# A change to a kernel

A Trainium2 kernel in raw Bass. Each change is traced through the code before it is run; then its result is given, and at the end why.

## The inputs

The reference program's inputs, by name, type and shape:

~~~text
x: float32 [32, 256, 384]
adj: bool [32, 256, 256]
L0_gnn_Wq: float32 [384, 384]
L0_gnn_bq: float32 [384]
L0_gnn_Wk: float32 [384, 384]
L0_gnn_bk: float32 [384]
L0_gnn_Wv: float32 [384, 384]
L0_gnn_bv: float32 [384]
L0_gnn_Wf: float32 [384, 384]
L0_gnn_bf: float32 [384]
L1_gnn_W: float32 [12, 384, 32]
L1_gnn_b: float32 [32]
L1_gnn_w_src: float32 [12, 32, 1]
L1_gnn_w_dst: float32 [12, 32, 1]
L1_gnn_H_w: float32 [384, 384]
L1_gnn_H_b: float32 [384]
~~~

## The kernel

This version passes the check below. Parts that the changes do not touch are left out, as marked.

~~~python
import concourse.bass as bass
from concourse import mybir
F32 = mybir.dt.float32
F32R = mybir.dt.float32r
BF16 = mybir.dt.bfloat16
U8 = mybir.dt.uint8
ALU = mybir.AluOpType
ACT = mybir.ActivationFunctionType
AX = mybir.AxisListType
P = 128
GRAPHS, NODES, H = 32, 256, 384
PAIRS = GRAPHS // 2
T = 2 * NODES // P
W = T * P
KC = H // P
NH, HD = 6, 64
AH, OD = 12, 32
E1 = OD + 1
UNITS = 2 * NH
SLOTS = 10
# ... lines 21 to 27 stand in the diff
SHIFT = 40.0
# ... lines 29 to 33 left out
        self.sem, self.per = nc.alloc_semaphore(name), per
    def upto(self, p, k):
        return p * self.per + k
def due(p, k):
    return not isinstance(p, int) or p > 0 or (p == 0 and k > 0)
class Chain:
    def __init__(self, nc, name):
        self.sem, self.per, self.count = nc.alloc_semaphore(name), None, 0
# ... lines 42 to 46 left out
    def link(self, eng, ins, p):
        self.count += 1
        ins.then_inc(self.sem, 1)
        eng.wait_ge(self.sem, (0 if isinstance(p, int) and p == 0 else p * self.per) + self.count)
def _banks():
    layer0 = [("A", c) for c in range(KC)] + PROJECTIONS + [("E", c) for c in range(KC)]
    for s in range(UNITS + 2):
        layer0 += [("S", s)] * (s < UNITS) + [("PT", s - 2)] * (s >= 2)
# ... lines 55 to 62 stand in the diff
    uses, totals = {}, []
    for lot in (layer0, layer1):
        last, count = {}, 0
# ... lines 66 to 75 left out
def graph_layers(nc, x, adj, adjT, Wq, Wk, Wv, Wf, W1, HwT, bq, bk, bv, bf, gb, w_src, w_dst, Hb, out):
# ... lines 77 to 82 left out
    w_names = ("Wq", "Wk", "Wv", "Wf", "W1", "Hw")
    w_dram = (Wq, Wk, Wv, Wf, W1, HwT)
    w_hi = {n: sb(n + "_hi", [P, KC, H], F32R) for n in w_names}
    w_lo = {n: sb(n + "_lo", [P, KC, H], F32R) for n in w_names}
    bf_b, Hb_b = sb("bf_b", [P, H]), sb("Hb_b", [P, H])
    wsrc_b, wdst_b, gb_b = sb("wsrc_b", [P, H]), sb("wdst_b", [P, H]), sb("gb_b", [P, OD])
    bq_c, bq8_c, bk_c, bv_c = sb("bq_c", [P, KC]), sb("bq8_c", [P, KC]), sb("bk_c", [P, KC]), sb("bv_c", [P, KC])
# ... lines 90 to 100 left out
    probs = sb("probs", [P, 4, 2, NODES])
    probsT = sb("probsT", [P, 2, 2, NODES])
    nmax, rsum, rinv = sb("nmax", [P, 4, 2]), sb("rsum", [P, 4, 2]), sb("rinv", [P, 4, 2])
# ... lines 104 to 107 left out
    hr, hy = sb("hr", [P, T, H]), sb("hy", [P, T, H])
    h1 = sb("h1", [P, T, AH, OD])
    gl = sb("gl", [P, T, H])
# ... lines 111 to 119 left out
    a_neg = sb("a_neg", [P, T, AH])
# ... lines 121 to 127 stand in the diff
    dinv = sb("dinv", [P, 2, NH])
    e_sb = sb("e_sb", [P, 2, H])
# ... lines 130 to 132 left out
    ctx = bank[3]
# ... lines 134 to 140 stand in the diff
    stat_done, rstd_done, ln1_done = sig("stat_done", 1), sig("rstd_done", 1), sig("ln1_done", T)
    xb_done, mask_done = sig("xb_done", 1), sig("mask_done", 1)
    hi_done, lo_done = sig("hi_done", KC), sig("lo_done", KC)
# ... lines 144 to 150 stand in the diff
    hr_done, hy_done = sig("hr_done", T), sig("hy_done", T)
    hi2_done, lo2_done = sig("hi2_done", KC), sig("lo2_done", KC)
    th_done, h1_done, gl_done, gate_done = sig("th_done", T), sig("h1_done", T), sig("gl_done", T), sig("gate_done", T)
# ... lines 154 to 160 left out
    e1_done, elu_done, w1_done, out_done, stored = (sig("e1_done", T), sig("elu_done", T), sig("w1_done", T),
# ... lines 162 to 164 left out
    chain_a2, chain_d2 = Chain(nc, "chain_a2"), Chain(nc, "chain_d2")
    def bank_of(name, k):
        return bank[USES[name, k][0]]
    def filled(name, k):
        return USES[name, k][1] + 1
# ... lines 170 to 176 left out
    def before(p, name, k):
        b, _, earlier = USES[name, k]
        if earlier[1:] == ("pair before",):
            what = ("acc", 0) if b in (6, 7) else earlier[0]
# ... lines 181 to 184 left out
    def used_before(p, name, k):
        signal, count, pair = before(p, name, k)
        return due(pair, count)
    def reader_done(p, name, k):
        signal, count, pair = before(p, name, k)
        return signal.sem, signal.upto(pair, count)
# ... lines 191 to 197 left out
    def sync_body(sp, pn, p0, p1, p2):
        if pn is not None:
            if due(pn - 1, 1):
                sp.wait_ge(ln1_done.sem, ln1_done.upto(pn - 1, T))
                settle(sp)
                sp.wait_ge(xb_done.sem, xb_done.upto(pn - 1, 1))
                settle(sp)
            sp.dma_start(x_sb[:, :, :], x_v[pn, :, :, :]).then_inc(x_in.sem, 16)
            if due(pn - 1, 1):
                sp.wait_ge(mask_done.sem, mask_done.upto(pn - 1, 1))
                settle(sp)
            sp.dma_start(adj_u[:, :, :], adj_v[pn, :, :, :]).then_inc(adj_in.sem, 16)
        if p2 is not None:
            for g in range(2):
# ... lines 212 to 218 stand in the diff
                settle(sp)
                sp.wait_ge(adjN_done.sem, adjN_done.upto(p0 - 1, 1))
                settle(sp)
            sp.dma_start(adjT_u[:, :, :], adjT_v[p0, :, :, :]).then_inc(adjT_in.sem, 16)
# ... lines 223 to 228 left out
    def project(o, name, t, c):
        return chunk_product(o[:, 0:H], c, hT_hi[:, c, seg(t)], hT_lo[:, c, seg(t)], w_hi[name][:, c, :], w_lo[name][:, c, :])
    def tensor_body(pe, p0, p1, p2):
        def s_rows(n, p):
            g, head = gat(n)
            if used_before(p, "SR", n):
                pe.wait_ge(*reader_done(p, "SR", n))
            o = bank_of("SR", n)
            for k in range(2):
                last = nc.tensor.matmul(o[:, k * NODES:(k + 1) * NODES], sel[:, head + k, :],
                                        sT[:, g * NODES:(g + 1) * NODES], start=True, stop=True)
            last.then_inc(use1.sem, 1)
        def gather(n, p):
            g, head = gat(n)
            first = head - head % NH
            if n == 0:
                pe.wait_ge(adjT_done.sem, adjT_done.upto(p, 1))
                pe.wait_ge(gl_done.sem, gl_done.upto(p, T))
                pe.wait_ge(h1_done.sem, h1_done.upto(p, T))
            elif n % 3 == 0:
                pe.wait_ge(acc_out.sem, acc_out.upto(p, 2 * (n // 3)))
            if n % 6 == 0:
                pe.wait_ge(x2_done.sem, x2_done.upto(p, 2 * g + 2))
            if n % 3 == 0:
                for i in range(2):
                    for j in range(2):
                        for part in range(3):
                            nc.tensor.matmul(acc[i][:, NH * E1:2 * NH * E1], adj_p[:, 2 * g + j, seg(i)],
                                             X[:, 2 * g + j, part, 1, first:first + NH, :],
                                             start=j == 0 and part == 0, stop=False, skip_group_check=True)
            pe.wait_ge(m_done.sem, m_done.upto(p, n + 1))
            for k in range(2):
                col = (head + k) % NH
                for i in range(2):
                    o = acc[i][:, 0:2 * NH * E1].rearrange("p (r h e) -> p r h e", r=2, h=NH)[:, :, col, :]
                    for j in range(2):
                        for part in range(3):
                            last = nc.tensor.matmul(o, Mp[:, n % 2, k, j, seg(i)], X[:, 2 * g + j, part, :, head + k, :],
                                                    start=False, stop=False, skip_group_check=True)
            last.then_inc(mm_done.sem, 1)
        def scores(n):
            c, g, side, head = unit(n)
            rows = slice(side * HD, (side + 1) * HD)
            if used_before(p0, "S", n):
                pe.wait_ge(*reader_done(p0, "S", n))
            o = bank_of("S", n)
            if n == 0:
                pe.wait_ge(q_done.sem, q_done.upto(p0, KC))
                pe.wait_ge(k_done.sem, k_done.upto(p0, KC))
# ... lines 278 to 284 left out
        def probs_T(n):
            if used_before(p0, "PT", n):
# ... lines 287 to 293 stand in the diff
            last.then_inc(use0.sem, 1)
        def context(n):
            c, g, side, head = unit(n)
            pe.wait_ge(pt_done.sem, pt_done.upto(p0, n + 1))
            if n == 0:
                pe.wait_ge(v_done.sem, v_done.upto(p0, T))
            if n == 0 and due(p0 - 1, KC):
                pe.wait_ge(clo_done.sem, clo_done.upto(p0 - 1, KC))
            if n % 4 == 0 and c > 0:
                pe.wait_ge(clo_done.sem, clo_done.upto(p0, c))
            for k in range(2):
                last = nc.tensor.matmul(ctx[side * HD:(side + 1) * HD, g * NODES:(g + 1) * NODES],
# ... lines 306 to 311 stand in the diff
                    pe.wait_ge(*reader_done(p0, "A", c))
                o = bank_of("A", c)
                for t in range(T):
                    if c == 0:
                        pe.wait_ge(ln1_done.sem, ln1_done.upto(p0, t + 1))
# ... lines 317 to 323 stand in the diff
            if p2 is not None and n + 1 < UNITS:
                s_rows(n + 1, p2)
            if p0 is not None:
                what, k = PROJECTIONS[slot]
                if used_before(p0, what, k):
                    pe.wait_ge(*reader_done(p0, what, k))
                o = bank_of(what, k)
                for c in range(KC):
                    if slot == 0:
# ... lines 333 to 341 left out
        if p1 is not None:
            for c in range(KC):
                if p0 is not None:
                    pe.wait_ge(*reader_done(p0, "E", c))
# ... lines 346 to 350 left out
                last.then_inc(e_filled.sem, 1)
# ... lines 352 to 370 stand in the diff
                settle(pe)
                o_b = bank_of("sT", 0)[:, :].bitcast(BF16)
                for t in range(T):
                    last = nc.tensor.transpose(o_b[0:3 * AH, seg(t)], s_parts[:, t, :], ident_b[:, :])
# ... lines 375 to 397 stand in the diff
                output(t, [KC - 1]).then_inc(use0.sem, 1)
            for t in range(3, T):
                pe.wait_ge(*reader_done(p0, "D", t))
                output(t, range(KC)).then_inc(use0.sem, 1)
    def vector_body(dve, pn, p0, p1, p2):
# ... lines 403 to 413 left out
        def neighbours(n, p):
            g, head = gat(n)
            dve.wait_ge(use1.sem, use1.upto(p, filled("SR", n)))
            if n >= 2:
                dve.wait_ge(mm_done.sem, mm_done.upto(p, n - 1))
            elif due(p - 1, UNITS):
                dve.wait_ge(mm_done.sem, mm_done.upto(p - 1, UNITS))
            o = bank_of("SR", n)
            for k in range(2):
                for j in range(2):
                    t = 2 * g + j
                    last = nc.vector.scalar_tensor_tensor(
                        Mp[:, n % 2, k, j, :], o[:, k * NODES:(k + 1) * NODES], d_neg[:, t, head + k:head + k + 1],
                        adj_n[:, t, :], ALU.is_ge, ALU.mult)
            last.then_inc(m_done.sem, 1)
        def acc_leave(q, p):
            g, hf = q // 2, q % 2
            heads = slice(hf * NH, (hf + 1) * NH)
            dve.wait_ge(mm_done.sem, mm_done.upto(p, 3 * q + 3))
            if q > 0:
                dve.wait_ge(f_done.sem, f_done.upto(p, 2 * q))
            elif due(p - 1, 2 * T):
                dve.wait_ge(f_done.sem, f_done.upto(p - 1, 2 * T))
            for i in range(2):
                t = 2 * g + i
                left, right = acc[i][:, 0:NH * E1], acc[i][:, NH * E1:2 * NH * E1]
                nc.vector.tensor_tensor(part1[:, i, :, :], left.rearrange("p (h e) -> p h e", h=NH),
                                        a_neg[:, t, heads].unsqueeze(2).broadcast_to([P, NH, E1]), ALU.mult)
                nc.vector.tensor_tensor(part2[:, i, :, :], right.rearrange("p (h e) -> p h e", h=NH),
                                        e_out[:, t, 1, heads].unsqueeze(2).broadcast_to([P, NH, E1]),
                                        ALU.mult).then_inc(acc_out.sem, 1)
        def divide(q, p, chain):
            g, hf = q // 2, q % 2
            heads = slice(hf * NH, (hf + 1) * NH)
            for i in range(2):
                dve.wait_ge(num_done.sem, num_done.upto(p, 2 * q + i + 1))
                last = nc.vector.reciprocal(dinv[:, i, :], part1[:, i, :, OD])
            chain.link(dve, last, p)
            for i in range(2):
                nc.vector.tensor_tensor(h1[:, 2 * g + i, heads, :], part1[:, i, :, 0:OD],
                                        dinv[:, i, :].unsqueeze(2).broadcast_to([P, NH, OD]),
                                        ALU.mult).then_inc(f_done.sem, 1)
        def elu(t):
            dve.wait_ge(e1_done.sem, e1_done.upto(p2, t + 1))
            v = h1[:, t, :, :].rearrange("p h e -> p (h e)")
            nc.vector.scalar_tensor_tensor(v, e_sb[:, t % 2, :], -1.0, v, ALU.add, ALU.max).then_inc(elu_done.sem, 1)
        def mix(tiles):
            for t in tiles:
                dve.wait_ge(w1_done.sem, w1_done.upto(p2, t + 1))
                dve.wait_ge(gate_done.sem, gate_done.upto(p2, t + 1))
                v = h1[:, t, :, :].rearrange("p h e -> p (h e)")
                last = nc.vector.scalar_tensor_tensor(v, gl[:, t, :], 1.0, v, ALU.add, ALU.mult)
# ... lines 466 to 472 stand in the diff
            nc.vector.scalar_tensor_tensor(cT_lo[:, c, :], ctx[:, :], bv_c[:, c:c + 1], cT_hi[:, c, :].bitcast(F32),
                                           ALU.add, ALU.subtract).then_inc(clo_done.sem, 1)
        if p0 is not None:
            for c in range(KC):
                dve.wait_ge(use0.sem, use0.upto(p0, filled("A", c)))
# ... lines 478 to 480 left out
                                               ALU.max, ALU.subtract).then_inc(lo_done.sem, 1)
# ... lines 482 to 489 stand in the diff
                dve.wait_ge(y_done.sem, y_done.upto(p1, T))
# ... lines 491 to 493 left out
                settle(dve)
# ... lines 495 to 505 stand in the diff
                if p0 is not None:
                    dve.wait_ge(use0.sem, use0.upto(p0, filled("A", KC - 1)))
                for t in range(T):
                    nc.vector.tensor_scalar(hn[:, t, :], y[:, t, :], mv2[:, t, 0:1], rstd2[:, t:t + 1],
# ... lines 510 to 517 stand in the diff
                o = bank_of("E", c)
# ... lines 519 to 543 stand in the diff
                nc.vector.tensor_reduce(sd[:, t, :], tw[:, t % 2, :, :], AX.X, ALU.add).then_inc(sd_done.sem, 1)
            if pn is not None and s == 0:
                dve.wait_ge(x_in.sem, x_in.upto(pn, 16))
# ... lines 547 to 553 left out
            if p1 is not None and s == 2:
                dve.wait_ge(adjT_in.sem, adjT_in.upto(p1, 16))
                nc.vector.tensor_scalar(adj_n[:, :, :], adjT_u[:, :, :], -1.0, None, ALU.mult).then_inc(adjN_done.sem, 1)
            if pn is not None and s == 3:
                dve.wait_ge(stat_done.sem, stat_done.upto(pn, 1))
# ... lines 559 to 567 left out
            if p1 is not None and s == 4:
# ... lines 569 to 576 left out
                nc.vector.tensor_scalar(d_neg[:, :, :], d_of, -1.0, None, ALU.mult).then_inc(dneg_done.sem, 1)
            if p1 is not None and s == 5:
# ... lines 579 to 584 left out
                nc.vector.scalar_tensor_tensor(e_in[:, :, 1, :], u_sb[:, :, :], LEAK, m_sb[:, :, :], ALU.mult, ALU.subtract)
                nc.vector.tensor_tensor(e_in[:, :, 2, :].rearrange(by_graph, c=2), d4, D4, ALU.subtract).then_inc(ein_done.sem, 1)
# ... lines 587 to 594 stand in the diff
                nc.vector.tensor_tensor(G[:, t % 2, 0, :, 0:OD], h1[:, t, :, :],
# ... lines 596 to 608 stand in the diff
                                        X[:, t, 0, :, :, :].rearrange(flat), ALU.subtract).then_inc(r_done.sem, 1)
            if p1 is not None and s == FIRST + 5:
# ... lines 611 to 617 stand in the diff
                    dve.wait_ge(xb_done.sem, xb_done.upto(p0, 1))
                if t == 0 and due(p0 - 1, T):
                    dve.wait_ge(hy_done.sem, hy_done.upto(p0 - 1, T))
                nc.vector.tensor_tensor(y[:, t, :], o[:, 0:H], xb[:, t, :], ALU.add).then_inc(y_done.sem, 1)
    def scalar_body(act, p0, p1, p2):
# ... lines 623 to 626 left out
        def context_high(c):
            act.wait_ge(pv_done.sem, pv_done.upto(p0, 4 * c + 4))
            nc.scalar.activation(cT_hi[:, c, :], ctx[:, :], ACT.Identity, bias=bv_c[:, c:c + 1]).then_inc(chi_done.sem, 1)
        if p0 is not None:
            for c in range(KC):
                act.wait_ge(use0.sem, use0.upto(p0, filled("A", c)))
                o = bank_of("A", c)
                nc.scalar.activation(hT_hi[:, c, :], o[:, :], ACT.Relu).then_inc(hi_done.sem, 1)
        for slot in range(SLOTS + 1):
            if p0 is not None and 0 <= slot - 1 < SLOTS:
                what, k = PROJECTIONS[slot - 1]
                act.wait_ge(use0.sem, use0.upto(p0, filled(what, k)))
                o = bank_of(what, k)
                if what == "Q":
                    nc.scalar.activation(qT[:, k, :], o[:, :], ACT.Identity, bias=bq8_c[:, k:k + 1],
                                         scale=float(HD) ** -0.5).then_inc(q_done.sem, 1)
                elif what == "K":
# ... lines 644 to 650 stand in the diff
                    if t >= 2:
                        act.wait_ge(elu_done.sem, elu_done.upto(p2, t - 1))
                    elif due(p2 - 1, T):
# ... lines 654 to 656 left out
                for t in tiles:
                    nc.scalar.activation(e_sb[:, t % 2, :], e_sb[:, t % 2, :], ACT.Exp, scale=-1.0).then_inc(e1_done.sem, 1)
        if p1 is not None:
            for c in range(KC):
                act.wait_ge(e_filled.sem, e_filled.upto(p1, c + 1))
# ... lines 662 to 673 stand in the diff
                if s >= 4:
                    act.wait_ge(use0.sem, use0.upto(p0, filled("PT", s - 4)))
                elif due(p0 - 1, 1):
                    act.wait_ge(use0.sem, use0.upto(p0 - 1, filled("PT", UNITS - 1)))
                for q in range(2):
# ... lines 679 to 686 stand in the diff
                if s == 0 and due(p1 - 1, T):
                    act.wait_ge(elu_done.sem, elu_done.upto(p1 - 1, T))
# ... lines 689 to 696 stand in the diff
                act.wait_ge(use0.sem, use0.upto(p0, filled("PT", n)))
                o = bank_of("PT", n)
                if n >= 2:
                    act.wait_ge(pv_done.sem, pv_done.upto(p0, n - 1))
                elif due(p0 - 1, UNITS):
# ... lines 702 to 715 stand in the diff
                act.wait_ge(adjT_in.sem, adjT_in.upto(p1, 16))
                if due(p1 - 1, UNITS):
                    act.wait_ge(mm_done.sem, mm_done.upto(p1 - 1, UNITS))
                nc.scalar.activation(adj_p[:, :, :], adjT_u[:, :, :], ACT.Copy).then_inc(adjT_done.sem, 1)
            if p1 is not None and s == 5:
                act.wait_ge(ein_done.sem, ein_done.upto(p1, 1))
# ... lines 722 to 739 stand in the diff
        if p0 is not None:
            context_high(KC - 1)
    def gpsimd_body(pool, pn, p0, p1, p2):
# ... lines 743 to 747 left out
        def sum_parts(q, p):
            for i in range(2):
                pool.wait_ge(acc_out.sem, acc_out.upto(p, 2 * q + i + 1))
                nc.gpsimd.tensor_tensor(part1[:, i, :, :].rearrange(flat), part1[:, i, :, :].rearrange(flat),
                                        part2[:, i, :, :].rearrange(flat), ALU.add).then_inc(num_done.sem, 1)
        def add_bias(g, p):
            for t in (2 * g, 2 * g + 1):
                pool.wait_ge(f_done.sem, f_done.upto(p, 4 * g + 2 + t % 2 + 1))
# ... lines 756 to 765 stand in the diff
                    pool.wait_ge(use0.sem, use0.upto(p0 - 1, filled("S", UNITS - 1)))
                settle(pool)
                nc.gpsimd.tensor_scalar(mask[:, :, :], adj_u[:, :, :], -MASKED, MASKED, ALU.mult, ALU.add).then_inc(mask_done.sem, 1)
            if p1 is not None and slot == 1:
                pool.wait_ge(stat2_done.sem, stat2_done.upto(p1, 1))
# ... lines 771 to 778 stand in the diff
            if p0 is not None and slot == 2:
                if due(p0 - 1, T):
# ... lines 781 to 785 left out
        for s in range(STEPS):
            if pn is not None and s == 1:
                pool.wait_ge(stat_done.sem, stat_done.upto(pn, 1))
# ... lines 789 to 791 left out
            if p1 is not None and s < T:
# ... lines 793 to 799 left out
                nc.gpsimd.tensor_tensor(tw[:, s % 2, AH:2 * AH, :].rearrange(flat), th_f,
                                        wdst_b[:, :], ALU.mult).then_inc(tw_done.sem, 1)
            if p1 is not None and s == 4:
# ... lines 803 to 828 stand in the diff
        @block.sync
# ... lines 830 to 844 stand in the diff
            with sp.Fori(3, PAIRS - 1) as i:
                sync_body(sp, i + 1, i, i - 1, i - 2)
            sync_body(sp, None, PAIRS - 1, PAIRS - 2, PAIRS - 3)
            sync_body(sp, None, None, PAIRS - 1, PAIRS - 2)
            sync_body(sp, None, None, None, PAIRS - 1)
            for g in range(2):
                sp.wait_ge(stored[g].sem, stored[g].upto(PAIRS, 0))
        @block.tensor
        def _(pe):
            pe.wait_ge(consts.sem, 6)
            pe.wait_ge(w_lo_done.sem, len(w_names))
            tensor_body(pe, 0, None, None)
            tensor_body(pe, 1, 0, None)
            tensor_body(pe, 2, 1, 0)
            with pe.Fori(3, PAIRS) as i:
                tensor_body(pe, i, i - 1, i - 2)
            tensor_body(pe, None, PAIRS - 1, PAIRS - 2)
            tensor_body(pe, None, None, PAIRS - 1)
        @block.vector
# ... lines 864 to 876 stand in the diff
            with dve.Fori(3, PAIRS - 1) as i:
                vector_body(dve, i + 1, i, i - 1, i - 2)
            vector_body(dve, None, PAIRS - 1, PAIRS - 2, PAIRS - 3)
            vector_body(dve, None, None, PAIRS - 1, PAIRS - 2)
            vector_body(dve, None, None, None, PAIRS - 1)
# ... lines 882 to 889 stand in the diff
            scalar_body(act, 1, 0, None)
            scalar_body(act, 2, 1, 0)
# ... lines 892 to 896 left out
        def _(pool):
# ... lines 898 to 907 left out
            for j in range(3):
                nc.gpsimd.affine_select(out=sel[:, :, :], in_=sel[:, :, :], compare_op=ALU.not_equal, fill=1.0,
                                        base=-AH * j, pattern=[[-1, AH], [0, P]], channel_multiplier=1).then_inc(set_up, 1)
                pool.wait_ge(set_up, 7 + j)
            pool.wait_ge(rows_in.sem, 16 * 8)
            pool.nop().then_inc(consts.sem, 1)
            pool.nop().then_inc(consts.sem, 2)
            gpsimd_body(pool, 0, None, None, None)
            gpsimd_body(pool, 1, 0, None, None)
            gpsimd_body(pool, 2, 1, 0, None)
# ... lines 918 to 948 left out
~~~

## The check

Each version is built for the chip and then run in the instruction-level simulator with its race detector on. The run must end, and the outputs must be finite and agree with the reference within bounds. A version can fail by a data race, a semaphore race, a deadlock, NaN or inf, wrong values, a read of memory that it has not written, or a refusal by the build. The simulator fills memory that was never written with NaN and refuses most reads of bytes that still belong to an earlier tile. The race detector takes semaphore waits and drains, with what follows from them, as order. Queue order serves between TensorE's matmuls and transposes, except in the row-tile case below; on another engine it does not order a compute instruction's write after an earlier compute instruction's read, whatever the distance. It also counts as data races, when nothing orders them, two engines on one PSUM bank and 32-partition quadrant, reads included; two matmuls from different row tiles of one tiling mode into one bank and quadrant; and two Pool instructions in which different Q7 cores both read or both write the same 16 partitions, the cores being counted from each operand's start partition. A wait on an engine's compute instruction covers its earlier compute instructions. Most reads of SBUF or PSUM bytes last written under another tensor's name are refused, padding included.

## Change 1, to the kernel above

~~~diff
--- before.py
+++ after.py
@@ -21,7 +21,9 @@
 PROJECTIONS = [("Q", c) for c in range(KC)] + [("K", c) for c in range(KC)] + [("V", t) for t in range(T)]
 STEPS = UNITS + 3
 FIRST = 9
-EARLY = 5
+EARLY = 6
+GATE = 3
+FACTORS = (6, 7, 9, 11)
 EPS = 1e-5
 MASKED = -9000000000000000.0
 LEAK = 0.2
@@ -55,8 +57,8 @@
     layer0 += [("D", t) for t in range(T)]
     layer0 = [(x, n % 3) for n, x in enumerate(layer0)]
     layer1 = []
-    for t in range(T):
-        layer1 += [("h", t), ("gate", t)]
+    for s in range(GATE + T):
+        layer1 += [("h", s)] * (s < T) + [("gate", s - GATE)] * (s >= GATE)
     layer1 += [("sT", 0)]
     layer1 = [(x, 4 + n % 4) for n, x in enumerate(layer1)]
     layer1 += [(("SR", n), 4 + (n + 1) % 2) for n in range(UNITS)]
@@ -121,7 +123,8 @@
     G = sb("G", [P, 2, 2, AH, E1])
     g_flat = G[:, :, :, :, :].rearrange("p s r h e -> p (s r h e)")
     tw = g_flat[:, 0:4 * H].rearrange("p (s h e) -> p s h e", s=2, e=OD)
-    stage = g_flat[:, 0:KC * H].rearrange("p (c n) -> p c n", c=KC)
+    stage = [y[:, 0:KC, :], hr[:, 0:KC, :], hy[:, 0:KC, :], gl[:, 0:KC, :], h1[:, 0:KC, :, :].rearrange("p c h e -> p c (h e)"),
+             g_flat[:, 0:KC * H].rearrange("p (c n) -> p c n", c=KC)]
     X = sb("X", [P, T, 3, 2, AH, E1], BF16)
     Mp = sb("Mp", [P, 2, 2, 2, NODES], BF16)
     part1, part2 = sb("part1", [P, 2, NH, E1]), sb("part2", [P, 2, NH, E1])
@@ -134,7 +137,8 @@
     acc = [bank[6], bank[7]]
     def sig(name, per):
         return Signal(nc, name, per)
-    w_in, w_hi_done, w_lo_done = sig("w_in", 0), sig("w_hi_done", 0), sig("w_lo_done", 0)
+    w_in = [sig("w_in_" + n, 0) for n in w_names]
+    w_hi_done, w_lo_done = sig("w_hi_done", 0), sig("w_lo_done", 0)
     rows_in, consts = sig("rows_in", 0), sig("consts", 0)
     x_in, adj_in, adjT_in = sig("x_in", 16), sig("adj_in", 16), sig("adjT_in", 16)
     use0, use1 = sig("use0", USES0), sig("use1", USES1)
@@ -144,7 +148,8 @@
     e_filled = sig("e_filled", KC)
     q_done, k_done, v_done = sig("q_done", KC), sig("k_done", KC), sig("v_done", T)
     max_done, exp_done, rinv_done = sig("max_done", UNITS), sig("exp_done", 2 * UNITS), sig("rinv_done", UNITS)
-    pn_done, pt_done, pv_done = sig("pn_done", 2 * UNITS), sig("pt_done", UNITS), sig("pv_done", UNITS)
+    pn0_done, pn1_done = sig("pn0_done", UNITS), sig("pn1_done", UNITS)
+    pt_done, pv_done = sig("pt_done", UNITS), sig("pv_done", UNITS)
     chi_done, clo_done, y_done = sig("chi_done", KC), sig("clo_done", KC), sig("y_done", T)
     adjT_done, adjN_done = sig("adjT_done", 1), sig("adjN_done", 1)
     stat2_done, rstd2_done, ln2_done = sig("stat2_done", 1), sig("rstd2_done", 1), sig("ln2_done", T)
@@ -212,7 +217,7 @@
                 sp.wait_ge(out_done.sem, out_done.upto(p2, 2 * g + 2))
                 settle(sp)
                 sp.dma_start(out_v[p2, :, 2 * g:2 * g + 2, :],
-                             h1[:, 2 * g:2 * g + 2, :, :].rearrange("p t h e -> p t (h e)")).then_inc(stored[g].sem, 16)
+                             hy[:, 2 * g:2 * g + 2, :]).then_inc(stored[g].sem, 16)
         if p0 is not None:
             if due(p0 - 1, 2):
                 sp.wait_ge(adjT_done.sem, adjT_done.upto(p0 - 1, 1))
@@ -287,7 +292,8 @@
                 pe.wait_ge(*reader_done(p0, "PT", n))
             o = bank_of("PT", n)
             for q in range(2):
-                pe.wait_ge(pn_done.sem, pn_done.upto(p0, 2 * n + q + 1))
+                pn = (pn0_done, pn1_done)[q]
+                pe.wait_ge(pn.sem, pn.upto(p0, n + 1))
                 for k in range(2):
                     last = nc.tensor.transpose(o[:, k * NODES + q * P:k * NODES + (q + 1) * P],
                                                probs[:, n % 4, q, seg(k)], ident[:, :])
@@ -306,6 +312,8 @@
                                         v_sb[:, 2 * g + k, head * HD:(head + 1) * HD], probsT[:, n % 2, k, :],
                                         start=k == 0, stop=k == 1)
             last.then_inc(pv_done.sem, 1)
+        if p2 is not None:
+            s_rows(EARLY + 1, p2)
         if p0 is not None:
             for c in range(KC):
                 if used_before(p0, "A", c):
@@ -317,7 +325,6 @@
                     last = nc.tensor.transpose(o[:, seg(t)], hn[:, t, seg(c)], ident[:, :])
                 last.then_inc(use0.sem, 1)
         if p2 is not None:
-            s_rows(EARLY + 1, p2)
             gather(EARLY, p2)
         for slot in range(SLOTS):
             n = EARLY + 1 + slot
@@ -352,19 +359,19 @@
         for s in range(STEPS):
             if p0 is not None and s < UNITS:
                 scores(s)
-            if p1 is not None and s < T:
-                for what, name in (("h", "W1"), ("gate", "Hw")):
-                    if used_before(p1, what, s):
-                        pe.wait_ge(*reader_done(p1, what, s))
+            for what, name, t in (("h", "W1", s), ("gate", "Hw", s - GATE)):
+                if p1 is not None and 0 <= t < T:
+                    if used_before(p1, what, t):
+                        pe.wait_ge(*reader_done(p1, what, t))
                     for c in range(KC):
-                        if s == 0 and what == "h":
+                        if s == 0:
                             pe.wait_ge(hi2_done.sem, hi2_done.upto(p1, c + 1))
                             pe.wait_ge(lo2_done.sem, lo2_done.upto(p1, c + 1))
-                        last = project(bank_of(what, s), name, s, c)
+                        last = project(bank_of(what, t), name, t, c)
                     last.then_inc(use1.sem, 1)
             if p0 is not None and 0 <= s - 2 < UNITS:
                 probs_T(s - 2)
-            if p1 is not None and s == FIRST - 1:
+            if p1 is not None and s == FIRST - 2:
                 if used_before(p1, "sT", 0):
                     pe.wait_ge(*reader_done(p1, "sT", 0))
                 pe.wait_ge(parts_done.sem, parts_done.upto(p1, 1))
@@ -375,23 +382,28 @@
                 last.then_inc(use1.sem, 1)
             if p1 is not None and s == FIRST:
                 pe.wait_ge(sT_done.sem, sT_done.upto(p1, 1))
-            if p1 is not None and 0 <= s - FIRST <= EARLY:
+            if p1 is not None and 0 <= s - FIRST < EARLY:
                 s_rows(s - FIRST, p1)
             if p0 is not None and 0 <= s - 3 < UNITS:
                 context(s - 3)
-            if p1 is not None and 0 <= s - FIRST - 1 < EARLY:
+            if p1 is not None and 0 <= s - FIRST - 1 < EARLY - 1:
                 gather(s - FIRST - 1, p1)
+        def output(t, chunks):
+            for c in chunks:
+                last = project(bank_of("D", t), "Wf", t, c)
+            return last
+        if p1 is not None:
+            s_rows(EARLY, p1)
         if p0 is not None:
-            def output(t, chunks):
-                for c in chunks:
-                    last = project(bank_of("D", t), "Wf", t, c)
-                return last
             pe.wait_ge(chi_done.sem, chi_done.upto(p0, KC - 1))
             pe.wait_ge(clo_done.sem, clo_done.upto(p0, KC - 1))
             for t in range(3):
                 if used_before(p0, "D", t):
                     pe.wait_ge(*reader_done(p0, "D", t))
                 output(t, range(KC - 1))
+        if p1 is not None:
+            gather(EARLY - 1, p1)
+        if p0 is not None:
             pe.wait_ge(chi_done.sem, chi_done.upto(p0, KC))
             pe.wait_ge(clo_done.sem, clo_done.upto(p0, KC))
             for t in range(3):
@@ -466,7 +478,7 @@
             chain_d2.link(dve, last, p2)
             for t in tiles:
                 v = h1[:, t, :, :].rearrange("p h e -> p (h e)")
-                nc.vector.scalar_tensor_tensor(v, v, 0.5, hy[:, t, :], ALU.mult, ALU.add).then_inc(out_done.sem, 1)
+                nc.vector.scalar_tensor_tensor(hy[:, t, :], v, 0.5, hy[:, t, :], ALU.mult, ALU.add).then_inc(out_done.sem, 1)
         def context_low(c):
             dve.wait_ge(pv_done.sem, pv_done.upto(p0, 4 * c + 4))
             dve.wait_ge(chi_done.sem, chi_done.upto(p0, c + 1))
@@ -482,8 +494,8 @@
         if p2 is not None:
             neighbours(EARLY + 1, p2)
         for slot in range(SLOTS + 1):
-            if p2 is not None and slot in (0, 3, 6):
-                acc_leave(slot // 3 + 1, p2)
+            if p2 is not None and slot in (2, 5):
+                acc_leave(slot // 3 + 2, p2)
             if p2 is not None and EARLY + 2 + slot < UNITS:
                 neighbours(EARLY + 2 + slot, p2)
             if p1 is not None and slot == 0:
@@ -495,11 +507,11 @@
                 for t in range(T):
                     last = nc.vector.bn_aggr(mv2[:, t, :], stats2[:, t, :])
                 last.then_inc(stat2_done.sem, 1)
-            if p2 is not None and slot in (1, 4, 7):
-                divide((slot - 1) // 3 + 1, p2, chain_d2)
-            if p2 is not None and slot in (2, 8):
-                elu((slot - 2) // 3)
-                elu((slot - 2) // 3 + 1)
+            if p2 is not None and slot in (0, 3, 6):
+                divide(slot // 3 + 1, p2, chain_d2)
+            if p2 is not None and slot in (3, 9):
+                elu((slot - 3) // 3)
+                elu((slot - 3) // 3 + 1)
             if p1 is not None and slot == 3:
                 dve.wait_ge(stat2_done.sem, stat2_done.upto(p1, 1))
                 dve.wait_ge(rstd2_done.sem, rstd2_done.upto(p1, 1))
@@ -510,8 +522,6 @@
                                             ALU.subtract, ALU.mult).then_inc(ln2_done.sem, 1)
             if p2 is not None and slot == 5:
                 mix((0, 1))
-            if p2 is not None and slot == 10:
-                mix((2, 3))
         if p1 is not None:
             for c in range(KC):
                 dve.wait_ge(e_filled.sem, e_filled.upto(p1, c + 1))
@@ -519,25 +529,33 @@
                 dve.wait_ge(hi2_done.sem, hi2_done.upto(p1, c + 1))
                 nc.vector.scalar_tensor_tensor(hT_lo[:, c, :], o[:, :], 0.0, hT_hi[:, c, :].bitcast(F32),
                                                ALU.max, ALU.subtract).then_inc(lo2_done.sem, 1)
+        if p2 is not None:
+            mix((2, 3))
         for s in range(STEPS):
             if p0 is not None and 0 <= s - 1 < UNITS:
                 n = s - 1
                 dve.wait_ge(exp_done.sem, exp_done.upto(p0, 2 * n + 2))
                 nc.vector.reciprocal(rinv[:, n % 4, :], rsum[:, n % 4, :]).then_inc(rinv_done.sem, 1)
+            if p0 is not None and s in (7, 11):
+                context_low((s - 7) // 4)
             if p0 is not None and s < UNITS:
                 dve.wait_ge(use0.sem, use0.upto(p0, filled("S", s)))
                 o = bank_of("S", s)
                 nc.vector.tensor_reduce(nmax[:, s % 4, :], o[:, :].rearrange("p (q k) -> p q k", q=2),
                                         AX.X, ALU.max, negate=True).then_inc(max_done.sem, 1)
-            if p0 is not None and s in (7, 11):
-                context_low((s - 7) // 4)
+            if p0 is not None and 0 <= s - 1 < UNITS:
+                n = s - 1
+                dve.wait_ge(rinv_done.sem, rinv_done.upto(p0, n + 1))
+                nc.vector.tensor_scalar(probs[:, n % 4, 1, :], probs[:, n % 4, 1, :], rinv[:, n % 4, 1:2], None,
+                                        ALU.mult).then_inc(pn1_done.sem, 1)
             if p1 is not None and s == FIRST + 4:
                 dve.wait_ge(aneg_done.sem, aneg_done.upto(p1, 1))
                 acc_leave(0, p1)
-            if p1 is not None and s < T:
-                dve.wait_ge(use1.sem, use1.upto(p1, filled("gate", s)))
-                o = bank_of("gate", s)
-                nc.vector.tensor_tensor(gl[:, s, :], o[:, 0:H], Hb_b[:, :], ALU.add).then_inc(gl_done.sem, 1)
+            if p1 is not None and 0 <= s - GATE < T:
+                t = s - GATE
+                dve.wait_ge(use1.sem, use1.upto(p1, filled("gate", t)))
+                o = bank_of("gate", t)
+                nc.vector.tensor_tensor(gl[:, t, :], o[:, 0:H], Hb_b[:, :], ALU.add).then_inc(gl_done.sem, 1)
             if p1 is not None and 0 <= s - 1 < T:
                 t = s - 1
                 dve.wait_ge(tw_done.sem, tw_done.upto(p1, t + 1))
@@ -587,8 +605,8 @@
             if p1 is not None and s == 6:
                 dve.wait_ge(e_done.sem, e_done.upto(p1, 2))
                 nc.vector.tensor_scalar(a_neg[:, :, :], e_out[:, :, 0, :], -1.0, None, ALU.mult).then_inc(aneg_done.sem, 1)
-            if p1 is not None and 0 <= s - 6 < T:
-                t = s - 6
+            if p1 is not None and s in FACTORS:
+                t = FACTORS.index(s)
                 if t >= 2:
                     dve.wait_ge(x2_done.sem, x2_done.upto(p1, t - 1))
                 dve.wait_ge(h1_done.sem, h1_done.upto(p1, t + 1))
@@ -596,13 +614,13 @@
                                         e_out[:, t, 2, :].unsqueeze(2).broadcast_to([P, AH, OD]), ALU.mult)
                 nc.vector.tensor_copy(G[:, t % 2, 0, :, OD:E1], e_out[:, t, 2, :].unsqueeze(2))
                 nc.vector.tensor_copy(G[:, t % 2, 1, :, OD:E1], e_leak[:, t, :].unsqueeze(2)).then_inc(g1_done.sem, 1)
-            if p1 is not None and 0 <= s - FIRST <= EARLY:
+            if p1 is not None and 0 <= s - FIRST < EARLY:
                 if s == FIRST:
                     dve.wait_ge(dneg_done.sem, dneg_done.upto(p1, 1))
                     dve.wait_ge(adjN_done.sem, adjN_done.upto(p1, 1))
                 neighbours(s - FIRST, p1)
-            if p1 is not None and 0 <= s - 7 < T:
-                t = s - 7
+            if p1 is not None and s - 1 in FACTORS:
+                t = FACTORS.index(s - 1)
                 dve.wait_ge(x0_done.sem, x0_done.upto(p1, t + 1))
                 flat = "p r h e -> p (r h e)"
                 nc.vector.tensor_tensor(G[:, t % 2, :, :, :].rearrange(flat), G[:, t % 2, :, :, :].rearrange(flat),
@@ -611,7 +629,12 @@
                 divide(0, p1, chain_d1)
         if p0 is not None:
             context_low(KC - 1)
-            for t in range(T):
+        if p1 is not None:
+            acc_leave(1, p1)
+        for t in range(T):
+            if p1 is not None and t == 3:
+                neighbours(EARLY, p1)
+            if p0 is not None:
                 dve.wait_ge(use0.sem, use0.upto(p0, filled("D", t)))
                 o = bank_of("D", t)
                 if t == 0:
@@ -644,7 +667,7 @@
                     nc.scalar.activation(kT[:, k, :], o[:, :], ACT.Identity, bias=bk_c[:, k:k + 1]).then_inc(k_done.sem, 1)
                 else:
                     nc.scalar.activation(v_sb[:, k, :], o[:, 0:H], ACT.Copy).then_inc(v_done.sem, 1)
-            if p2 is not None and slot in (2, 8):
+            if p2 is not None and slot in (2, 7):
                 tiles = (0, 1) if slot == 2 else (2, 3)
                 for t in tiles:
                     act.wait_ge(v1_done.sem, v1_done.upto(p2, t + 1))
@@ -662,12 +685,13 @@
                 o = bank_of("E", c)
                 nc.scalar.activation(hT_hi[:, c, :], o[:, :], ACT.Relu).then_inc(hi2_done.sem, 1)
         for s in range(STEPS):
+            if p0 is not None and s in (7, 11):
+                context_high((s - 7) // 4)
             if p0 is not None and 0 <= s - 1 < UNITS:
                 n = s - 1
                 act.wait_ge(rinv_done.sem, rinv_done.upto(p0, n + 1))
-                for q in range(2):
-                    nc.scalar.activation(probs[:, n % 4, q, :], probs[:, n % 4, q, :], ACT.Copy,
-                                         scale=rinv[:, n % 4, q:q + 1]).then_inc(pn_done.sem, 1)
+                nc.scalar.activation(probs[:, n % 4, 0, :], probs[:, n % 4, 0, :], ACT.Copy,
+                                     scale=rinv[:, n % 4, 0:1]).then_inc(pn0_done.sem, 1)
             if p0 is not None and s < UNITS:
                 o = bank_of("S", s)
                 act.wait_ge(max_done.sem, max_done.upto(p0, s + 1))
@@ -679,8 +703,6 @@
                     nc.scalar.activation(probs[:, s % 4, q, :], o[:, q * NODES:(q + 1) * NODES], ACT.Exp,
                                          bias=nmax[:, s % 4, q:q + 1],
                                          accum_out=rsum[:, s % 4, q:q + 1]).then_inc(exp_done.sem, 1)
-            if p0 is not None and s in (7, 11):
-                context_high((s - 7) // 4)
             if p1 is not None and s < T:
                 act.wait_ge(use1.sem, use1.upto(p1, filled("h", s)))
                 o = bank_of("h", s)
@@ -689,8 +711,8 @@
                 if s >= 2:
                     act.wait_ge(tw_done.sem, tw_done.upto(p1, s - 1))
                 nc.scalar.activation(th[:, s % 2, :, :].rearrange(flat), o[:, 0:H], ACT.Tanh).then_inc(th_done.sem, 1)
-                if s % 2 == 0 and due(p1 - 1, 16):
-                    act.wait_ge(stored[s // 2].sem, stored[s // 2].upto(p1 - 1, 16))
+                if s == 0 and due(p1 - 1, T):
+                    act.wait_ge(out_done.sem, out_done.upto(p1 - 1, T))
                 nc.scalar.activation(h1[:, s, :, :].rearrange(flat), o[:, 0:H], ACT.Copy).then_inc(h1_done.sem, 1)
             if p0 is not None and 0 <= s - 2 < UNITS:
                 n = s - 2
@@ -702,14 +724,12 @@
                     act.wait_ge(pv_done.sem, pv_done.upto(p0 - 1, UNITS))
                 nc.scalar.activation(probsT[:, n % 2, :, :].rearrange("p k q -> p (k q)"), o[:, :], ACT.Copy).then_inc(pt_done.sem, 1)
             if p1 is not None and s < 2:
-                if s == 0 and due(p1 - 1, T):
-                    act.wait_ge(out_done.sem, out_done.upto(p1 - 1, T))
                 if s == 0:
                     act.wait_ge(ln2_done.sem, ln2_done.upto(p1, T))
                 for t in (2 * s, 2 * s + 1):
                     nc.scalar.activation(hr[:, t, :], hn[:, t, :], ACT.Relu).then_inc(hr_done.sem, 1)
-            if p1 is not None and 0 <= s - 1 < T:
-                t = s - 1
+            if p1 is not None and 0 <= s - GATE - 1 < T:
+                t = s - GATE - 1
                 act.wait_ge(gl_done.sem, gl_done.upto(p1, t + 1))
                 nc.scalar.activation(gl[:, t, :], gl[:, t, :], ACT.Tanh, scale=0.5).then_inc(gate_done.sem, 1)
             if p1 is not None and s == 4:
@@ -722,18 +742,18 @@
                 nc.scalar.activation(e_out[:, :, 0:2, :], e_in[:, :, 0:2, :], ACT.Exp)
                 nc.scalar.activation(e_out[:, :, 2, :], e_in[:, :, 2, :], ACT.Exp, bias=shift_c[:, :]).then_inc(e_done.sem, 1)
                 nc.scalar.activation(e_leak[:, :, :], e_in[:, :, 2, :], ACT.Exp, scale=LEAK, bias=shift_c[:, :]).then_inc(e_done.sem, 1)
-            if p1 is not None and 0 <= s - 7 < T:
-                t = s - 7
+            if p1 is not None and s - 1 in FACTORS:
+                t = FACTORS.index(s - 1)
                 act.wait_ge(r_done.sem, r_done.upto(p1, t + 1))
                 nc.scalar.activation(X[:, t, 1, :, :, :].rearrange(flat4), G[:, t % 2, :, :, :].rearrange(flat4),
                                      ACT.Copy).then_inc(x1_done.sem, 1)
-            if p1 is not None and 0 <= s - 6 < T:
-                t = s - 6
+            if p1 is not None and s in FACTORS:
+                t = FACTORS.index(s)
                 act.wait_ge(g1_done.sem, g1_done.upto(p1, t + 1))
                 act.wait_ge(g2_done.sem, g2_done.upto(p1, t + 1))
                 nc.scalar.activation(X[:, t, 0, :, :, :].rearrange(flat4), G[:, t % 2, :, :, :].rearrange(flat4),
                                      ACT.Copy).then_inc(x0_done.sem, 1)
-            if p1 is not None and s == FIRST - 1:
+            if p1 is not None and s == FIRST - 2:
                 act.wait_ge(use1.sem, use1.upto(p1, filled("sT", 0)))
                 o = bank_of("sT", 0)
                 nc.scalar.activation(sT[0:3 * AH, :], o[:, :].bitcast(BF16)[0:3 * AH, 0:W], ACT.Copy).then_inc(sT_done.sem, 1)
@@ -756,10 +776,10 @@
                 nc.gpsimd.tensor_tensor(h1[:, t, :, :], h1[:, t, :, :],
                                         gb_b[:, :].unsqueeze(1).broadcast_to([P, AH, OD]), ALU.add).then_inc(v1_done.sem, 1)
         for slot in range(SLOTS + 1):
-            if p2 is not None and slot in (0, 3, 6):
-                sum_parts(slot // 3 + 1, p2)
-            if p2 is not None and slot in (1, 7):
-                add_bias(slot // 7, p2)
+            if p2 is not None and slot in (2, 5):
+                sum_parts(slot // 3 + 2, p2)
+            if p2 is not None and slot in (0, 6):
+                add_bias(slot // 6, p2)
             if p0 is not None and slot == 0:
                 pool.wait_ge(adj_in.sem, adj_in.upto(p0, 16))
                 if due(p0 - 1, 1):
@@ -771,8 +791,8 @@
                 settle(pool)
                 chain_p1.link(pool, nc.gpsimd.tensor_scalar(veps2[:, :], mv2[:, :, 1], EPS, None, ALU.add), p1)
                 nc.gpsimd.tensor_tensor(rstd2[:, :], veps2[:, :], half[:, 0:T], ALU.pow).then_inc(rstd2_done.sem, 1)
-            if p2 is not None and slot in (3, 9):
-                for t in ((0, 1) if slot == 3 else (2, 3)):
+            if p2 is not None and slot in (4, 9):
+                for t in ((0, 1) if slot == 4 else (2, 3)):
                     pool.wait_ge(elu_done.sem, elu_done.upto(p2, t + 1))
                     v = h1[:, t, :, :].rearrange(flat)
                     nc.gpsimd.tensor_tensor(v, v, hr[:, t, :], ALU.subtract).then_inc(w1_done.sem, 1)
@@ -803,26 +823,31 @@
                 pool.wait_ge(dm_done.sem, dm_done.upto(p1, 1))
                 settle(pool)
                 nc.gpsimd.partition_all_reduce(dmax[:, :], dmax2[:, :], P, bass.bass_isa.ReduceOp.max).then_inc(dmax_done.sem, 1)
-            if p1 is not None and 0 <= s - 6 < T:
-                t = s - 6
+            if p1 is not None and s in FACTORS:
+                t = FACTORS.index(s)
                 pool.wait_ge(e_done.sem, e_done.upto(p1, 2))
                 pool.wait_ge(h1_done.sem, h1_done.upto(p1, t + 1))
                 if t >= 2:
                     pool.wait_ge(x2_done.sem, x2_done.upto(p1, t - 1))
                 nc.gpsimd.tensor_tensor(G[:, t % 2, 1, :, 0:OD], h1[:, t, :, :],
                                         e_leak[:, t, :].unsqueeze(2).broadcast_to([P, AH, OD]), ALU.mult).then_inc(g2_done.sem, 1)
-            if p1 is not None and 0 <= s - 7 < T:
-                t = s - 7
+            if p1 is not None and s - 1 in FACTORS:
+                t = FACTORS.index(s - 1)
                 f3 = "p r h e -> p (r h e)"
                 pool.wait_ge(x1_done.sem, x1_done.upto(p1, t + 1))
                 nc.gpsimd.tensor_tensor(X[:, t, 2, :, :, :].rearrange(f3), G[:, t % 2, :, :, :].rearrange(f3),
                                         X[:, t, 1, :, :, :].rearrange(f3), ALU.subtract).then_inc(x2_done.sem, 1)
-            if p1 is not None and s == 11:
+            if p1 is not None and s == FACTORS[-1] + 2:
                 pool.wait_ge(hr_done.sem, hr_done.upto(p1, T))
+                for g in range(2):
+                    if due(p1 - 1, 16):
+                        pool.wait_ge(stored[g].sem, stored[g].upto(p1 - 1, 16))
                 for t in range(T):
                     nc.gpsimd.tensor_tensor(hy[:, t, :], hr[:, t, :], y[:, t, :], ALU.add).then_inc(hy_done.sem, 1)
             if p1 is not None and s == FIRST + 4:
                 sum_parts(0, p1)
+        if p1 is not None:
+            sum_parts(1, p1)
     shift_c = sb("shift_c", [P, 1])
     block = nc.Block()
     with block:
@@ -830,15 +855,13 @@
         def _(sp):
             sp.dma_start(x_sb[:, :, :], x_v[0, :, :, :]).then_inc(x_in.sem, 16)
             sp.dma_start(adj_u[:, :, :], adj_v[0, :, :, :]).then_inc(adj_in.sem, 16)
-            for n, w in enumerate(w_dram):
-                if n:
-                    sp.wait_ge(w_hi_done.sem, n)
-                    sp.wait_ge(w_lo_done.sem, n)
-                sp.dma_start(stage, w.rearrange("(c p) n -> p c n", p=P)).then_inc(w_in.sem, 16)
+            sp.dma_start(stage[0], w_dram[0].rearrange("(c p) n -> p c n", p=P)).then_inc(w_in[0].sem, 16)
+            for col, dst in ((bq, bq_c), (bk, bk_c), (bv, bv_c)):
+                sp.dma_start(dst[:, :], col).then_inc(rows_in.sem, 16)
             for row, dst in ((bf, bf_b), (Hb, Hb_b), (w_src, wsrc_b), (w_dst, wdst_b), (gb, gb_b)):
                 sp.dma_start(dst[:, :], row.partition_broadcast(P).rearrange("p a n -> p (a n)")).then_inc(rows_in.sem, 16)
-            for col, dst in ((bq, bq_c), (bk, bk_c), (bv, bv_c)):
-                sp.dma_start(dst[:, :], col).then_inc(rows_in.sem, 16)
+            for n in range(1, len(w_names)):
+                sp.dma_start(stage[n], w_dram[n].rearrange("(c p) n -> p c n", p=P)).then_inc(w_in[n].sem, 16)
             sync_body(sp, 1, 0, None, None)
             sync_body(sp, 2, 1, 0, None)
             sync_body(sp, 3, 2, 1, 0)
@@ -864,13 +887,13 @@
         def _(dve):
             nc.vector.memset(shift_c[:, :], SHIFT).then_inc(consts.sem, 2)
             dve.wait_ge(consts.sem, 2)
+            vector_body(dve, 0, None, None, None)
             for n, name in enumerate(w_names):
                 dve.wait_ge(w_hi_done.sem, n + 1)
-                nc.vector.tensor_tensor(w_lo[name][:, :, :], stage, w_hi[name][:, :, :].bitcast(F32),
+                nc.vector.tensor_tensor(w_lo[name][:, :, :], stage[n], w_hi[name][:, :, :].bitcast(F32),
                                         ALU.subtract).then_inc(w_lo_done.sem, 1)
             dve.wait_ge(rows_in.sem, 16 * 8)
             nc.vector.tensor_scalar(bq8_c[:, :], bq_c[:, :], float(HD) ** -0.5, None, ALU.mult).then_inc(consts.sem, 1)
-            vector_body(dve, 0, None, None, None)
             vector_body(dve, 1, 0, None, None)
             vector_body(dve, 2, 1, 0, None)
             vector_body(dve, 3, 2, 1, 0)
@@ -882,8 +905,8 @@
         @block.scalar
         def _(act):
             for n, name in enumerate(w_names):
-                act.wait_ge(w_in.sem, 16 * (n + 1))
-                nc.scalar.activation(w_hi[name][:, :, :], stage, ACT.Copy).then_inc(w_hi_done.sem, 1)
+                act.wait_ge(w_in[n].sem, 16)
+                nc.scalar.activation(w_hi[name][:, :, :], stage[n], ACT.Copy).then_inc(w_hi_done.sem, 1)
             act.wait_ge(rows_in.sem, 16 * 8)
             act.wait_ge(consts.sem, 6)
             scalar_body(act, 0, None, None)
~~~

### Trace

1. Hunks in order.
   - EARLY 5→6, GATE=3, FACTORS=(6,7,9,11).
   - layer1 delays gates by three, which shifts banks 4-7.
   - `stage` becomes six views: y, hr, hy, gl, h1, G.
   - `w_in` becomes six semaphores; `pn_done` splits into pn0 (ScalarE) and pn1 (VectorE).
   - The store reads hy; mix writes hy.
   - PE: s_rows(7) moves earlier, gates delayed, sT at s=7, SR/gather limits, gather(5) moves between the output parts.
   - VectorE, ScalarE and Pool: acc_leave, divide, elu, mix, context and factor steps move.
   - ScalarE: h1 waits `out_done`. Pool: hy waits `stored`.
   - Prologue: rows DMAs lose the weight waits; `vector_body(dve, 0, ...)` precedes the low weight parts.

2. Banks of layer1: h0..h2 in 4,5,6, h3 in 7, gate0..gate3 in 4,5,6,7, sT in 4, SR0 in 5. PE issues h3 then gate0 at s=3, gates 1..3 at s=4..6, sT at s=7, matching the list. Does acc in banks 6 and 7 start before the gate readers finish? gather(0) waits `gl_done.upto(p, T)`, so all four gate reads are past. The body of `before` is partly left out.

3. Could the gather shift deadlock? s_rows(0..5) run at s=9..14, gathers 0..4 at s=10..14. gather(3) at s=13 waits acc_out 2; VectorE does acc_leave(0) at s=13 after mm_done 3, given by gather(2) at s=12, and before neighbours(4). After the loop, gather(5) needs m_done 6, from neighbours(5) at s=14. acc_leave(1) waits mm_done 6 and f_done 2 from divide(0) at s=14. neighbours(6) then waits mm_done 5. gather(6) in the next body waits acc_out 4 and x2_done 4, both already issued. No cycle appears.

4. Slots: divide(1) at slot 0 waits num_done 4 from `sum_parts(1, p1)` in the earlier body. acc_leave(2) at slot 2 waits mm_done 9; neighbours(8) is at slot 0, so gather(8) can run, and f_done 4 is from divide(1). divide(2) at slot 3, acc_leave(3) at slot 5 with mm_done 12, neighbours(11) at slot 3, divide(3) at slot 6. add_bias(1) at slot 6 waits f_done 7 and 8. ScalarE tiles 2,3 at slot 7, elu at slot 9, Pool subtraction at slot 9, mix((2,3)) after layer-two lows. Each producer's waits are satisfied earlier in this sequence.

5. Does hy as output race? Pool rewrites hy at s=13 after `stored[g].upto(p1 - 1, 16)`, and that store waits out_done for the same pair. In the last body without p0, mix still waits w1_done, issued by Pool after the hy writes. h1 is rewritten after out_done T, so the last VectorE reads of h1 are covered; hr follows the same wait on ScalarE. gl's rewrite follows the chain_d2 link after mix reads it. These accesses are ordered.

6. Is probs half 1 safe on VectorE? It waits exp_done 2n+2 and rinv_done n+1 before tensor_scalar; PE waits pn1 n+1. When reciprocal n+4 reuses rinv, exp_done for n+4 follows ScalarE's wait on PT n, which followed pn1. So the same-engine write after read is ordered by semaphores. The operands are SBUF with a [P,1] scalar, legal for the engine.

7. Factors: t=2 at s=9 waits x2_done 1, from Pool at s=7; t=3 at s=11 waits x2_done 2, from s=8. r for t runs one step later, after x0. tw last runs around s=4, before G at s=6. gather(0) needs x2_done 2 and gets it at s=8. context_low(0) at s=7 waits pv_done 4 (PE s=6) and chi_done 1, the first ScalarE item at s=7. All close.

8. Weight staging: six destinations and six semaphores, so each `wait_ge(w_in[n].sem, 16)` has one increment source. ScalarE may enter its bodies only at consts 6, whose bq8 increment follows all VectorE low parts, so hr and h1 rewrites do not meet stage reads. y, gl, hy and G have their first body writes downstream of those weights. VectorE's body 0 needs only x, and rstd from Pool, which needs rows_in; no row DMA waits for VectorE any more.

9. That last fact touches `consts`. Its increments are VectorE memset +2, Pool nops +1 and +2, VectorE bq8 +1, total 6. VectorE runs `memset(shift_c...).then_inc(consts.sem, 2)` then `dve.wait_ge(consts.sem, 2)`. What keeps Pool's +1, +2 out of that wait?

10. In the old code Pool's `pool.wait_ge(rows_in.sem, 16 * 8)` preceded the nops, and the row DMAs came after sync's `wait_ge(w_lo_done.sem, n)` for n up to 5. w_lo_done is given by VectorE after its consts wait. So the nops were ordered after VectorE passed value 2.

11. The new sync queue issues stage[0], three columns and five rows with no wait at all. rows_in reaches 128 with VectorE untouched. The visible Pool waits are set_up 7+j, incremented by Pool's affine_selects, and rows_in. Then +1 and +2 take consts to 3 with the memset possibly unfinished, so the wait for 2 can be met by either source. Lines 898-907 are left out; nothing printed restores the order. In typical timing the memset wins, but no wait or drain makes it so.

12. Does this also become a data race? shift_c is read by ScalarE only after consts reaches 6, which needs all increments, and VectorE does not read it. So the fault is confined to the semaphore: the removed weight waits were the only printed order between Pool's increments and VectorE's wait. The other wait, PE's `consts.sem, 6`, needs the full total and is unambiguous.

13. The data paths, banks and slot ordering traced here hold; values are unaffected. The one fault found sits in the prologue and, being an absence of order, does not depend on the schedule for a detector that works by ordering. The forecast is a semaphore race on `consts`, with the unseen Pool setup lines as the main doubt.

Verdict before the run: it fails with a semaphore race (chance of passing: 22 in 100).

### Result

The version failed with a semaphore race.

~~~text
SemaphoreRace: Pool (I-6942) increments semaphore 109:consts from 3 to 5 and is not ordered after DVE (I-3778)'s wait for it >= 2, which can be met by DVE (I-3776) (incremented it to 2) and also by this update: on hardware the wait may pass after either.
~~~

## Trying a fix

Steps 9 to 11 found this: DVE (I-3776) is the memset's +2, the DVE wait for 2 is I-3778, and Pool (I-6942) is the second nop, 3 to 5. Pool must wait for the memset's increment before its own; that keeps the prologue's unblocked row DMAs.

~~~diff
--- before.py
+++ after.py
@@ -934,4 +934,5 @@
                 pool.wait_ge(set_up, 7 + j)
             pool.wait_ge(rows_in.sem, 16 * 8)
+            pool.wait_ge(consts.sem, 2)
             pool.nop().then_inc(consts.sem, 1)
             pool.nop().then_inc(consts.sem, 2)
~~~

Both Pool increments now follow the memset's +2, the only one that either wait for 2 counts. VectorE's later +1 follows its own wait, so it cannot supply Pool's wait first. The total stays 6 and the memset needs nothing from Pool, so no cycle arises. The remaining risk is a second fault in the moved steady-state work or the left-out setup, which this early stop could have hidden. Chance of passing: 77 in 100.

The patched version passed the check.

The pass confirms that ordering Pool's increments after the memset's is enough for the check; the patched version was not run on a chip. The patch cures the fault. It gives up only Pool's freedom to post its nops, and enter its first body, before the memset completes. No second fault showed, so the hidden-fault risk in the forecast did not materialise. The moved hunks passed together, and no run tested one alone.

## Why change 1 failed

For a wait for at least a count, an increment that the wait did not count is safe when it is ordered after the wait, or after the increments that the wait counted. The patch supplies the second order. Before the change the first held, through sync's waits on `w_lo_done` ahead of the row and column DMAs.

In the printed code only ScalarE reads `shift_c`, after the full total of 6. An early pass of VectorE's wait would therefore spoil no data on a chip, so likely only the checker objects (not run).

The trace in hindsight. The verdict before the run was right. Steps 9 to 11 decided it and hold: the total of 6, Pool's share of 3, and the lost path through `w_lo_done`.

Step 2 left `before` partly unseen, and step 11 left Pool lines 898-907 unseen. The message settles the latter: nothing there restores the order. The patched version keeps the moved gathers, the staging and the hy output, and its pass supports steps 2 to 8 as far as the checker goes. Step 12's view that only the semaphore is at fault fits the printed reads of `shift_c`; the chip side is not run. Step 12 is incomplete where it calls PE's wait the other one: ScalarE also waits for 6 on `consts`, and that wait too needs the full total.

To carry over. When a change removes waits from one queue's prologue, recheck every partial-count wait on a semaphore with several incrementers: without the removed waits, each increment that the wait does not count and that can meet it in place of one that it counts must still be ordered after the wait, or after the increments that it counts.
